# A change to a kernel

A Trainium2 kernel in raw Bass. Each change is traced through the code before it is run; then its result is given, and at the end why.

## The inputs

From the reference program:

~~~python
kernel_name = 'mk_conv_preact_d4_conv_nchw128_r2_4c5b57'
~~~

The reference program's inputs, by name, type and shape:

~~~text
x: float32 [16, 64, 32, 32]
L0_conv_W_in: float32 [128, 64]
L0_conv_conv_w: float32 [64, 1, 4]
L0_conv_conv_b: float32 [64]
L0_conv_W_xproj: float32 [8, 64]
L0_conv_W_dt: float32 [64, 4]
L0_conv_b_dt: float32 [64]
L0_conv_A_log: float32 [64, 2]
L0_conv_D_param: float32 [64]
L0_conv_W_out: float32 [64, 64]
L0_conv_ln_g: float32 [64]
L0_conv_ln_b: float32 [64]
L1_conv_gamma: float32 [64]
L1_conv_beta: float32 [64]
L1_conv_w_lbp: float32 [64, 64, 3, 3]
L1_conv_w_1x1: float32 [64, 64, 1, 1]
L1_conv_b_1x1: float32 [64]
L2_conv_w1: float32 [32, 64]
L2_conv_b1: float32 [32]
L2_conv_a1: float32 []
L2_conv_w2: float32 [32, 64]
L2_conv_b2: float32 [32]
L2_conv_a2: float32 []
L2_conv_wa: float32 [64, 64]
L2_conv_ba: float32 [64]
L2_conv_aa: float32 []
L3_conv_theta_s: float32 [64, 2]
L3_conv_w_dw: float32 [64]
L3_conv_w_pw: float32 [64, 64]
~~~

## The kernel

This version passes the check below. Parts that the changes do not touch are left out, as marked.

~~~python
import numpy as np
import concourse.bass as bass
from concourse import mybir
from concourse.alu_op_type import AluOpType as ALU
from contextlib import ExitStack
F32 = mybir.dt.float32
F32R = mybir.dt.float32r
BF16 = mybir.dt.bfloat16
ACT = mybir.ActivationFunctionType
AX = mybir.AxisListType
P = 128
IMAGES, C, HH, WW = 16, 64, 32, 32
L = HH * WW
HALF = L // 2
PAIRS = IMAGES // 2
STATE = 2
RANK = 4
TAPS = 4
CR = C // 2
CHUNKS = L // P
PW = WW + 2
EPS = 1e-5
MATS = (["winx", "winz"] + ["bc%d" % n for n in range(2 * STATE)] + ["wout", "w11", "wpw", "wa",
        "ba", "e1w", "e2w", "mean64", "pairs", "batch", "ident"] + ["lbp%d" % t for t in range(9)])
COLS = ["cw0", "cw1", "cw2", "cw3", "cb", "bdt", "al0", "al1", "dpar", "lng", "lnb", "gamma",
# ... lines 26 to 36 left out
NPACK = _at
class Chain:
    def __init__(self, eng, sem):
        self.eng, self.sem, self.base, self.k, self.fixed = eng, sem, 0, 0, 0
    def link(self, ins):
        self.k += 1
        ins.then_inc(self.sem, 1)
        self.eng.wait_ge(self.sem, self.base + self.k)
    def enter(self, i, per):
        self.fixed, self.per = self.fixed + self.k, per
        self.base, self.k = self.fixed + i * per, 0
    def leave(self, turns):
        assert self.k == self.per, (self.k, self.per)
        self.fixed += turns * self.per
        self.base, self.k = self.fixed, 0
def need(eng, sem, value):
    if not (isinstance(value, int) and value <= 0):
        eng.wait_ge(sem, value)
def before(p, h):
    return (p, 0) if h else (p - 1, 1)
def after(p, h):
    return (p + 1, 0) if h else (p, 1)
def build(nc, x, pack, out):
    with ExitStack() as ctx:
        def sb(name, shape, dt=F32):
            return ctx.enter_context(nc.sbuf_tensor(name, shape, dt))
        X = sb("X", [P, PAIRS, L])
        W = sb("W", [P, NPACK])
        RA = sb("RA", [P, PAIRS, L])
        RB = sb("RB", [P, 2 * PAIRS * L])
        R = sb("R", [P, 8 * L], F32R)
        WS = sb("WS", [P, 2, 9, P], F32R)
        WDT = sb("WDT", [P, P])
        SM = sb("SM", [P, 512])
        EX = sb("EX", [P, 4 * L])
        MB = sb("MB", [P, 2, CHUNKS, 2], BF16)
        IB = sb("IB", [P, P], BF16)
        PS = ctx.enter_context(nc.psum_tensor("PS", [P, 8, HALF], F32))
        def mat(name, w=P):
            return W[:, OFF[name]:OFF[name] + w]
        def col(name, n=P):
            return W[0:n, OFF[name]:OFF[name] + 1]
        def bank(n):
            return PS[:, n, :]
        def two(n):
            return PS[:, n:n + 2, :].rearrange("p a b -> p (a b)")
        def pair(t, p):
            if isinstance(p, int):
                return t[:, p, :]
            return t[:, bass.ds(p, 1), :].rearrange("p a n -> p (a n)")
        def half(t, p, h):
            if isinstance(p, int):
                return t[:, p, h * HALF:(h + 1) * HALF]
            return t[:, bass.ds(p, 1), h * HALF:(h + 1) * HALF].rearrange("p a n -> p (a n)")
        at = [0]
        def small(*shape):
            n = int(np.prod(shape))
            v = SM[:, at[0]:at[0] + n]
            at[0] += n
            assert at[0] <= 512
            names = "abc"[:len(shape)]
            if len(shape) > 1:
                v = v.rearrange("p (%s) -> p %s" % (" ".join(names), " ".join(names)),
                                **dict(zip(names[:-1], shape)))
            return v
        BST = small(PAIRS, 2, 6)
        MV = small(PAIRS, 2)
        GS = small(PAIRS, 2)
        SQ = small(PAIRS)
        VAR = small(PAIRS)
        MHALF = small(PAIRS)
        SC = small(PAIRS)
        SH = small(PAIRS)
        SB = small(PAIRS)
        TB = small(PAIRS)
        BM = small(2, PAIRS)
        BS = small(2)
        BT = small(8)
        ANEG = small(STATE)
        AEXP = small(STATE)
        OMA = small(2)
        AB = small(2)
        MEANO = small(1)
        MX = small(2, CHUNKS, 2)
        MXX = small(2, CHUNKS)
        EPSC = small(1)
        XS = RA
        ZS = RB[:, 0:PAIRS * L].rearrange("p (a n) -> p a n", a=PAIRS)
        TMP = RB[:, PAIRS * L:2 * PAIRS * L]
        G = [TMP[:, b * L:(b + 1) * L] for b in range(2)]
        AC = [TMP[:, (2 + b) * L:(3 + b) * L] for b in range(2)]
        def temp(n):
            k = [2 * n, 2 * n + 1]
            return [TMP[:, i * HALF:(i + 1) * HALF] if i < 16 else EX[:, (i - 16) * HALF:(i - 15) * HALF]
                    for i in k]
# ... lines 132 to 141 left out
        def padded(n):
            return R[:, n * PW * PW:(n + 1) * PW * PW].rearrange("p (a c) -> p a c", a=PW)
        UH, UL = [padded(0), padded(1)], [padded(2), padded(3)]
        UF = [TMP[:, b * L:(b + 1) * L] for b in range(2)]
        GF = [TMP[:, (2 + b) * L:(3 + b) * L] for b in range(2)]
        YF = [TMP[:, (4 + b) * L:(5 + b) * L] for b in range(2)]
        def inner(u):
            return u[:, 1:HH + 1, 1:WW + 1]
        def stack(b, par, e):
            k = (b * 2 + par) * 2 + e
            return R[:, k * L:(k + 1) * L]
        G3 = RA
        SLOTS = 4
        PT = [[RB[:, (2 * n + par) * L:(2 * n + par + 1) * L] for par in range(2)] for n in range(SLOTS)]
        SA = [[RB[:, (8 + 2 * g + par) * L:(9 + 2 * g + par) * L] for par in range(2)] for g in range(2)]
        V = [RB[:, (12 + b) * L:(13 + b) * L].rearrange("p (c m) -> p c m", c=CHUNKS) for b in range(2)]
        GB = RB[:, 14 * L:15 * L]
        RC = RB[:, 15 * L:16 * L]
        ex = [EX[:, i * HALF:(i + 1) * HALF] for i in range(8)]
        EQ, ER, EF, VT, OT = ex[0:2], ex[2:4], ex[4:6], ex[6], ex[7]
        CG = 16
        D = RB[:, 0:PAIRS * L].rearrange("p (c g) -> p c g", c=C)
        AM = [[RB[:, PAIRS * L + (2 * n + a) * CG * P:PAIRS * L + (2 * n + a + 1) * CG * P]
               .rearrange("p (c m) -> p c m", c=CG) for a in range(2)] for n in range(2)]
        D1 = ex[0:2]
        HATV, HATW = [EX[:, i * HALF:(i + 1) * HALF].rearrange("p (c y) -> p c y", c=CG) for i in (2, 3)]
        E = RA.rearrange("p b n -> p (b n)").rearrange("p (x g c) -> p x g c", g=4, c=C)
# ... lines 169 to 179 left out
        s = {n: ctx.enter_context(nc.semaphore(n)) for n in names}
        x_in = [ctx.enter_context(nc.semaphore("x_in%d" % p)) for p in range(PAIRS)]
# ... lines 182 to 184 left out
        def transposed_out(copy, n):
            q, xb = divmod(n, 8)
            src = bank(n % 4).rearrange("p (x a c) -> p x a c", x=4, a=2)
            dst = D.rearrange("p c (q a x) -> p q x a c", q=2, a=2)[:, q, 4 * xb:4 * xb + 4]
            for a in range(2):
                last = copy(dst[:, :, a], src[:, :, a])
            return last
        def back_out(copy, n):
            q, xb = divmod(n, 8)
            src = bank(n % 4).rearrange("p (x b y) -> p x b y", x=4, b=4)
            dst = S3[:, 4 * q:4 * q + 4, :].rearrange("p b (y x) -> p x b y", x=WW)[:, 4 * xb:4 * xb + 4]
            return copy(dst, src)
        @block.sync
        def _(sp):
            sp.dma_start(W[:, :], pack).then_inc(s["packed"], 16)
            for p in range(PAIRS):
                sp.dma_start(X[:, p, :], xd[:, p, :]).then_inc(x_in[p], 16)
            for p in range(PAIRS):
                sp.wait_ge(s["res_done"], 2 * p + 2)
                sp.dma_start(od[:, p, :], X[:, p, :]).then_inc(s["stored"], 16)
            sp.wait_ge(s["stored"], 16 * PAIRS)
        @block.vector
        def _(v):
# ... lines 208 to 225 left out
            def stats(p, h):
                if isinstance(p, int):
                    return v.bn_stats(BST[:, p, h, :], half(X, p, h))
                return v.bn_stats(BST[:, bass.ds(p, 1), h, :].rearrange("p a k -> p (a k)"), half(X, p, h))
# ... lines 230 to 258 left out
            def taps(p, b):
                v.wait_ge(s["xz_mm"], p + 1)
                need(v, s["silux_done"], p - 1)
                xp = two(4 * b)
                link(v.tensor_scalar(AC[b], xp, col("cw3"), col("cb"), ALU.mult, ALU.add))
                for j in (1, 2, 3):
                    i = v.scalar_tensor_tensor(AC[b][:, j:L], xp[:, 0:L - j], col("cw%d" % (3 - j)),
                                               AC[b][:, j:L], ALU.mult, ALU.add)
                    if j < 3:
                        link(i)
                i.then_inc(s["taps_done"], 1)
# ... lines 270 to 276 left out
            def soft(p, h):
                n = 2 * p + h
                v.wait_ge(s["e_done"], n + 1)
                need(v, s["dt_done"], n - 1)
                v.tensor_scalar(tU[h], tE[h], 1.0, None, ALU.add).then_inc(s["u_done"], 1)
                v.wait_ge(s["dt_mm"], n + 1)
                need(v, s["da_done"], n - 1)
                need(v, s["dtx_done"], n - 1)
                v.tensor_scalar(tM[h], bank(0), col("bdt"), 0.0, ALU.add, ALU.max).then_inc(s["dt_read"], 1)
                v.wait_ge(s["u_done"], n + 1)
                v.scalar_tensor_tensor(tN[h], tU[h], -1.0, tE[h], ALU.add, ALU.subtract)\
                    .then_inc(s["nd_done"], 1)
# ... lines 289 to 309 left out
            def norm(p, h):
                n = 2 * p + h
                v.wait_ge(s["r_done"], n + 1)
                v.tensor_tensor(tR[h], bank(5), tR[h], ALU.mult).then_inc(s["o_read"], 1)
                v.wait_ge(s["o_read"], n + 1)
                v.scalar_tensor_tensor(half(X, p, h), tR[h], col("lng"), half(X, p, h), ALU.mult, ALU.add)\
                    .then_inc(s["blk0_done"], 1)
                v.wait_ge(s["blk0_done"], n + 1)
                return stats(p, h)
            def turn(p, h, lead=True, lag=True):
                scan(p, h)
                if lead:
                    soft(*after(p, h))
                if lag:
                    norm(*before(p, h))
# ... lines 325 to 343 left out
            link(v.tensor_tensor(b1, b1, SQ, ALU.add))
            v.tensor_reduce(BS, BM, AX.X, ALU.add).then_inc(s["stat_ready"], 1)
            v.wait_ge(s["group_mm"], 3)
            link(v.tensor_copy(BT[:, 0:2], PS[:, 7, 0:2]))
# ... lines 348 to 357 left out
            def low(p, b):
                v.wait_ge(s["uh_done"], p + 1)
                need(v, s["conv_mm"], 2 * p - 2)
                v.tensor_tensor(inner(UL[b]), UF[b].rearrange("p (y x) -> p y x", y=HH), inner(UH[b]),
                                ALU.subtract).then_inc(s["ul_done"], 1)
            def relu(p, b):
                v.wait_ge(s["g1_ready"], p + 1)
                need(v, s["w1_mm"], 2 * p - 2)
                for h in range(2):
                    q = slice(h * HALF, (h + 1) * HALF)
                    v.wait_ge(s["conv_mm"], 2 * p + h + 1)
                    v.scalar_tensor_tensor(YF[b][:, q], bank(2 * b + h), 0.0, GF[b][:, q], ALU.max, ALU.add)\
                        .then_inc(s["y1_done"], 1)
            def add1(p, b):
                for h in range(2):
                    v.wait_ge(s["w1_mm"], 2 * p + h + 1)
                    v.scalar_tensor_tensor(half(X, p, h), bank(4 + 2 * b + h), col("b11"), half(X, p, h),
                                           ALU.add, ALU.add).then_inc(s["x1_done"], 1)
                v.wait_ge(s["x1_done"], 2 * p + 2)
                for h in range(2):
                    i = stats(p, h)
                return i
            def turn1(p, b, lead=True, lag=True):
                if lead:
                    low(p + 1, 1 - b)
                relu(p, b)
                if lag:
                    return add1(p - 1, 1 - b)
            low(0, 0)
            turn1(0, 0, lag=False)
            turn1(1, 1)
            with v.Fori(1, PAIRS // 2 - 1) as k:
                turn1(2 * k, 0)
                turn1(2 * k + 1, 1)
            turn1(PAIRS - 2, 0)
            turn1(PAIRS - 1, 1, lead=False)
            link(add1(PAIRS - 1, 1))
            coefs(3)
            for b in range(2):
                for par in range(2):
                    i = v.memset(stack(b, par, 1)[96:98, :].bitcast(F32), -1.0)
            i.then_inc(s["minus_done"], 1)
            def values(q, b):
                for c in range(2):
                    v.wait_ge(s["asm_mm"], 2 * q + c + 1)
                    ba = mat("ba").unsqueeze(1).to_broadcast([P, CHUNKS // 2, P])
                    v.tensor_tensor(VT.rearrange("p (c m) -> p c m", c=CHUNKS // 2),
                                    bank(6 + c).rearrange("p (c m) -> p c m", c=CHUNKS // 2),
                                    ba, ALU.add).then_inc(s["asm_read"], 1)
                    v.wait_ge(s["asm_read"], 2 * q + c + 1)
                    vh = V[b][:, c * 4:c * 4 + 4, :].rearrange("p c m -> p (c m)")
                    v.tensor_scalar(vh, VT, 0.0, col("aa"), ALU.min, ALU.mult).then_inc(s["v_part"], 1)
                    v.wait_ge(s["v_part"], 2 * q + c + 1)
                    v.scalar_tensor_tensor(vh, VT, 0.0, vh, ALU.max, ALU.add).then_inc(s["v_done"], 1)
                    v.wait_ge(s["v_done"], 2 * q + c + 1)
            def operand(q, b, t):
                e, h = divmod(t, 2)
                cols = slice(h * HALF, (h + 1) * HALF)
                for par in range(2):
                    n = 8 * q + 2 * t + par
                    st = stack(b, par, e)
                    v.wait_ge(s["e_read"], n + 1)
                    link(v.scalar_tensor_tensor(EF[par][0:96, :], ER[par][0:96, :], OMA[0:96, e:e + 1],
                                                EQ[par][0:96, :], ALU.mult, ALU.add))
                    v.tensor_copy(st[0:96, cols], EF[par][0:96, :]).then_inc(s["hi_done"], 1)
                    v.wait_ge(s["hi_done"], n + 1)
                    r = slice(64, 96) if e == 0 else slice(32, 64)
                    v.tensor_tensor(st[r, cols], EF[par][r, :], st[r, cols], ALU.subtract)\
                        .then_inc(s["lo_done"], 1)
            def maxima(q, t):
                for par in range(2):
                    for h in range(2):
                        v.wait_ge(s["s_mm"], 32 * q + 4 * t + 2 * par + h + 1)
                        v.tensor_reduce(MX[:, par, t, h:h + 1], bank(2 + h), AX.X, ALU.max)\
                            .then_inc(s["s_read"], 1)
            def max_parts(q):
                v.wait_ge(s["s_read"], 32 * q + 32)
                need(v, s["mrow_mm"], 4 * q)
                link(v.tensor_reduce(MXX, MX, AX.X, ALU.max))
                link(v.tensor_copy(MB[:, :, :, 0], MXX))
                v.tensor_tensor(MB[:, :, :, 1], MXX, MB[:, :, :, 0], ALU.subtract).then_inc(s["m_ready"], 1)
            def finish(p):
                v.wait_ge(s["pv_done"], CHUNKS * (p + 1))
                for h in range(2):
                    n = 2 * p + h
                    v.wait_ge(s["rec_done"], n + 1)
                    v.tensor_tensor(OT, bank(h), RC[:, h * HALF:(h + 1) * HALF], ALU.mult)\
                        .then_inc(s["acc_read"], 1)
                    v.wait_ge(s["acc_read"], n + 1)
                    v.tensor_tensor(half(X, p, h), OT, half(X, p, h), ALU.add).then_inc(s["x2_done"], 1)
                    v.wait_ge(s["x2_done"], n + 1)
                    i = stats(p, h)
                return i
            def attend(p, b, lead=True, lag=True):
                if lag:
                    finish(p - 1)
                if lead:
                    scores(p + 1, 1 - b)
            def scores(q, b):
                values(q, b)
                for t in range(4):
                    operand(q, b, t)
                for t in range(CHUNKS):
                    maxima(q, t)
                max_parts(q)
            scores(0, 0)
            attend(0, 0, lag=False)
            with v.Fori(0, PAIRS // 2 - 1) as k:
                ch.enter(k, 2 * 10)
                attend(2 * k + 1, 1)
                attend(2 * k + 2, 0)
                ch.leave(PAIRS // 2 - 1)
            attend(PAIRS - 1, 1, lead=False)
            link(finish(PAIRS - 1))
            coefs(4)
            v.memset(RB[:, PAIRS * L:PAIRS * L + 2 * CG * P], 0.0).then_inc(s["am_zero"], 1)
            v.wait_ge(s["am_zero"], 2)
            grid = mat("grid", WW).unsqueeze(1).to_broadcast([P, CG, WW])
            def hats(g):
                if g >= 2:
                    v.wait_ge(s["s2_mm"], (g - 1) * CG // 4)
                for a, th in ((0, "thy"), (1, "thx")):
                    tv = mat(th, C)[:, g * CG:(g + 1) * CG].unsqueeze(2).to_broadcast([P, CG, WW])
                    link(v.tensor_tensor(HATV, grid, tv, ALU.add))
                    link(v.tensor_scalar(HATW, HATV, -1.0, 1.0, ALU.mult, ALU.add))
                    link(v.scalar_tensor_tensor(HATW, HATV, 1.0, HATW, ALU.add, ALU.min))
                    for q in range(4):
                        r = slice(32 * q, 32 * q + 32)
                        i = v.tensor_scalar(AM[g % 2][a][r, :, 32 * q:32 * q + 32], HATW[r], 0.0, None, ALU.max)
                    i.then_inc(s["am_ready"], 1)
            hats(0)
# ... lines 489 to 492 left out
            for n in range(16):
                v.wait_ge(s["s1_mm"], n + 1)
                need(v, s["s2_mm"], n - 1)
                v.tensor_copy(D1[n % 2], bank(n % 2)).then_inc(s["s1_copied"], 1)
                if n in (5, 9):
                    hats(2 + n // 9)
# ... lines 499 to 501 left out
            with v.Fori(0, PAIRS // 2) as k:
                for j in range(4):
                    v.wait_ge(s["pw_mm"], 4 * k + j + 1)
                    v.tensor_tensor(half(X, 2 * k + j // 2, j % 2), bank(4 + j),
                                    half(X, 2 * k + j // 2, j % 2), ALU.add).then_inc(s["res_done"], 1)
        @block.scalar
        def _(a):
            act = a.activation
            ch = Chain(a, s["act_step"])
            link = ch.link
            a.wait_ge(s["packed"], 16)
            act(AEXP, W[:, OFF["al0"]:OFF["al0"] + STATE], ACT.Exp).then_inc(s["exp_a"], 1)
            def gates(p, b):
                a.wait_ge(s["xz_mm"], p + 1)
                act(pair(ZS, p), two(4 * b + 2), ACT.Silu).then_inc(s["siluz_done"], 1)
                a.wait_ge(s["taps_done"], p + 1)
                act(pair(XS, p), AC[b], ACT.Silu).then_inc(s["silux_done"], 1)
            with a.Fori(0, PAIRS // 2) as k:
                gates(2 * k, 0)
# ... lines 521 to 523 left out
            def soft(p, h):
                n = 2 * p + h
                a.wait_ge(s["dt_mm"], n + 1)
                need(a, s["nd_done"], n - 1)
                act(tE[h], bank(0), ACT.Abs, bias=col("bdt")).then_inc(s["dta_read"], 1)
                a.wait_ge(s["dta_read"], n + 1)
                act(tE[h], tE[h], ACT.Exp, scale=-1.0).then_inc(s["e_done"], 1)
            def soft_log(p, h):
                n = 2 * p + h
                a.wait_ge(s["nd_done"], n + 1)
                act(tU[h], tU[h], ACT.Ln).then_inc(s["ln_done"], 1)
            def grow(p, h):
                n = 2 * p + h
                a.wait_ge(s["dt_done"], n + 1)
                need(a, s["y_done"], n - 1)
                for j in range(STATE):
                    i = act(tA[h][j], tM[h], ACT.Exp, scale=ANEG[:, j:j + 1])
                i.then_inc(s["da_done"], 1)
            def norm(p, h):
                n = 2 * p + h
                a.wait_ge(s["o_mm"], n + 1)
                need(a, s["v_mm"], n - 1)
                act(tQ[h], bank(5), ACT.Square).then_inc(s["sq_done"], 1)
                a.wait_ge(s["v_mm"], n + 1)
                need(a, s["blk0_done"], n - 1)
                link(act(tR[h], bank(6), ACT.Ln, bias=EPSC))
                act(tR[h], tR[h], ACT.Exp, scale=-0.5).then_inc(s["r_done"], 1)
            def turn(p, h, lead=True, lag=True):
                grow(p, h)
                if lead:
                    soft(*after(p, h))
                if lag:
                    norm(*before(p, h))
                if lead:
                    soft_log(*after(p, h))
            soft(0, 0)
            soft_log(0, 0)
            turn(0, 0, lag=False)
            turn(0, 1)
            with a.Fori(1, PAIRS - 1) as p:
                ch.enter(p - 1, 2)
                turn(p, 0)
                turn(p, 1)
                ch.leave(PAIRS - 2)
            turn(PAIRS - 1, 0)
            turn(PAIRS - 1, 1, lead=False)
            norm(PAIRS - 1, 1)
            def high(p, b):
                a.wait_ge(s["u_ready"], p + 1)
                need(a, s["conv_mm"], 2 * p - 2)
                act(inner(UH[b]), UF[b].rearrange("p (y x) -> p y x", y=HH), ACT.Copy)\
                    .then_inc(s["uh_done"], 1)
            a.wait_ge(s["zero_done"], 1)
            high(0, 0)
            high(1, 1)
            with a.Fori(1, PAIRS // 2) as k:
                high(2 * k, 0)
                high(2 * k + 1, 1)
            a.wait_ge(s["coef_ready"], 4)
            def parts(q, t):
                e = t // 2
                for par in range(2):
                    n = 8 * q + 2 * t + par
                    a.wait_ge(s["e_mm"], n + 1)
                    need(a, s["hi_done"], n - 1)
                    act(EQ[par][0:96, :], PS[0:96, 6 + par, :], ACT.Identity,
                        bias=AB[0:96, e:e + 1], scale=col("a%d" % (e + 1), 96))
                    act(ER[par][0:96, :], PS[0:96, 6 + par, :], ACT.Relu, bias=col("b%d" % (e + 1), 96))\
                        .then_inc(s["e_read"], 1)
            def probs(p, j):
                slot = PT[j % SLOTS]
                n = CHUNKS * p + j
                need(a, s["pv_done"], n - SLOTS + 1)
                need(a, s["add_done"], 6 * p + (-2, -2, -1, 0, 1, 1, 2, 3)[j])
                for par in range(2):
                    for h in range(2):
                        a.wait_ge(s["t_mm"], 4 * n + 2 * par + h + 1)
                        act(slot[par][:, h * HALF:(h + 1) * HALF], bank(4 + h), ACT.Exp)\
                            .then_inc(s["p_ready"], 1)
            def max_rows(q, b):
                for par in range(2):
                    for h in range(2):
                        a.wait_ge(s["mrow_mm"], 4 * q + 2 * par + h + 1)
                        act(stack(b, par, 0)[96:98, h * HALF:(h + 1) * HALF], PS[96:98, 2 + h, :],
                            ACT.Copy).then_inc(s["m_copied"], 1)
            def inverse(p):
                for h in range(2):
                    n = 2 * p + h
                    q = slice(h * HALF, (h + 1) * HALF)
                    a.wait_ge(s["sum_mm"], n + 1)
                    act(RC[:, q], bank(6 + h), ACT.Ln).then_inc(s["sum_read"], 1)
                    a.wait_ge(s["sum_read"], n + 1)
                    act(RC[:, q], RC[:, q], ACT.Exp, scale=-1.0).then_inc(s["rec_done"], 1)
            def attend(p, b, lead=True, lag=True):
                for j in range(CHUNKS):
                    probs(p, j)
                    if j == 0 and lag:
                        inverse(p - 1)
                    if j < 4 and lead:
                        parts(p + 1, j)
                if lead:
                    max_rows(p + 1, 1 - b)
            for t in range(4):
                parts(0, t)
            max_rows(0, 0)
            attend(0, 0, lag=False)
            with a.Fori(0, PAIRS // 2 - 1) as k:
                attend(2 * k + 1, 1)
                attend(2 * k + 2, 0)
            attend(PAIRS - 1, 1, lead=False)
            inverse(PAIRS - 1)
            a.wait_ge(s["coef_ready"], 5)
            for p in (0, 1, 4, 5):
                act(G3[:, p, :], X[:, p, :], ACT.Identity, bias=SH[:, p:p + 1], scale=SC[:, p:p + 1])\
                    .then_inc(s["g3_act"], 1)
            def copy(o, i):
                return act(o, i, ACT.Copy)
            for n in range(0, 16, 2):
                a.wait_ge(s["tr_mm"], n + 1)
                transposed_out(copy, n).then_inc(s["tr_act"], 1)
            for n in range(16):
                a.wait_ge(s["s2_mm"], n + 1)
                act(E[:, :, :, 4 * n:4 * n + 4].rearrange("p x g c -> p c g x"),
                    bank(2 + n % 2).rearrange("p (c g x) -> p c g x", c=4, g=4), ACT.Copy)\
                    .then_inc(s["s2_copied"], 1)
            for n in range(0, 16, 2):
# ... lines 650 to 652 left out
        def _(g):
            ch = Chain(g, s["pool_step"])
            link = ch.link
            def power(turn):
                g.wait_ge(s["var_ready"], turn + 1)
                if turn == 2:
                    g.tensor_tensor(BT[:, 4:5], BT[:, 3:4], MHALF[:, 0:1], ALU.pow).then_inc(s["pow_done"], 1)
                else:
                    g.tensor_tensor(SC, VAR, MHALF, ALU.pow).then_inc(s["pow_done"], 1)
            g.memset(R[:, 0:4 * PW * PW].bitcast(F32), 0.0).then_inc(s["zero_done"], 1)
# ... lines 663 to 670 left out
            def soft(p, h):
                n = 2 * p + h
                g.wait_ge(s["ln_done"], n + 1)
                g.wait_ge(s["dt_read"], n + 1)
                link(g.tensor_tensor(tM[h], tM[h], tU[h], ALU.add))
                g.tensor_tensor(tM[h], tM[h], tN[h], ALU.subtract).then_inc(s["dt_done"], 1)
                g.wait_ge(s["dt_done"], n + 1)
                need(g, s["b_read"], n - 1)
                g.tensor_tensor(tX[h], tM[h], half(XS, p, h), ALU.mult).then_inc(s["dtx_done"], 1)
            def output(p, h):
                n = 2 * p + h
                g.wait_ge(s["hc_done"], n + 1)
                need(g, s["o_mm"], n - 1)
                link(g.tensor_tensor(tY[h], tA[h][0], tA[h][1], ALU.add))
                g.tensor_tensor(tY[h], tY[h], half(ZS, p, h), ALU.mult).then_inc(s["y_done"], 1)
# ... lines 686 to 711 left out
            def normed(q):
                need(g, s["e_mm"], 8 * q)
                g.tensor_scalar(GB, X[:, q, :], SC[:, q:q + 1], SH[:, q:q + 1], ALU.mult, ALU.add)\
                    .then_inc(s["gb_ready"], 1)
            def sums(p, lead=True):
                for j in (1, 2, 3, 5, 6, 7):
                    grp = j // 4
                    g.wait_ge(s["p_ready"], 4 * (CHUNKS * p + j) + 4)
                    if j % 4 == 1:
                        need(g, s["sum_mm"], 2 * p)
                    for par in range(2):
                        first = PT[(j - 1) % SLOTS][par] if j % 4 == 1 else SA[grp][par]
                        i = g.tensor_tensor(SA[grp][par], first, PT[j % SLOTS][par], ALU.add)
                    i.then_inc(s["add_done"], 1)
                    g.wait_ge(s["add_done"], 6 * p + (0, 1, 2, 3, 0, 4, 5, 6)[j])
                    if j == 3 and lead:
                        normed(p + 2)
# ... lines 729 to 739 left out
        def _(t):
            mm = t.matmul
            def group(turn):
                t.wait_ge(s["stat_ready"], turn + 1)
                if turn == 2:
                    i = mm(PS[:, 7, 0:2], mat("batch"), BS)
                else:
                    i = mm(PS[:, 7, 0:2 * PAIRS], mat("pairs"), MV.rearrange("p a b -> p (a b)"))
                i.then_inc(s["group_mm"], 1)
# ... lines 749 to 753 left out
            def project(p, b):
                t.wait_ge(s["g_ready"], p + 1)
                need(t, s["taps_done"], p - 1)
                need(t, s["siluz_done"], p - 1)
                for w, o in (("winx", 0), ("winz", 2)):
                    for h in range(2):
                        i = mm(bank(4 * b + o + h), mat(w), G[b][:, h * HALF:(h + 1) * HALF])
                i.then_inc(s["xz_mm"], 1)
# ... lines 762 to 769 left out
            def dt(p, h):
                n = 2 * p + h
                need(t, s["dt_read"], n)
                need(t, s["dta_read"], n)
                mm(bank(0), WDT[:, :], half(XS, p, h)).then_inc(s["dt_mm"], 1)
            def states(p, h, o):
                n = 2 * p + h
                need(t, s["c_read" if o else "b_read"], n)
                for j in range(STATE):
                    i = mm(bank(1 + 2 * o + j), mat("bc%d" % (2 * o + j)), half(XS, p, h))
                i.then_inc(s["c_mm" if o else "b_mm"], 1)
            def project_out(p, h):
                n = 2 * p + h
                t.wait_ge(s["y_done"], n + 1)
                need(t, s["o_read"], n)
                mm(bank(5), mat("wout"), tY[h]).then_inc(s["o_mm"], 1)
            def variance(p, h):
                n = 2 * p + h
                t.wait_ge(s["sq_done"], n + 1)
                need(t, s["r_done"], n)
                mm(bank(6), mat("mean64"), tQ[h]).then_inc(s["v_mm"], 1)
            def turn(p, h, lead=True, lag=True):
                if lead:
                    dt(*after(p, h))
                if lag:
                    project_out(*before(p, h))
                if lead:
                    states(*after(p, h), 0)
                if lag:
                    variance(*before(p, h))
                if lead:
                    states(*after(p, h), 1)
# ... lines 802 to 816 left out
            def conv(p, b, h):
# ... lines 818 to 820 left out
                need(t, s["y1_done"], 2 * p + h - 3)
                rows = HH // 2
                for n, (w, u) in enumerate(((0, UH), (0, UL), (1, UH))):
                    for tap in range(9):
                        y, xx = divmod(tap, 3)
                        i = mm(PS[:, 2 * b + h, :].rearrange("p (y x) -> p y x", y=rows), WS[:, w, tap, :],
                               u[b][:, h * rows + y:h * rows + y + rows, xx:xx + WW],
                               start=(n == 0 and tap == 0), stop=(n == 2 and tap == 8))
                i.then_inc(s["conv_mm"], 1)
            def pointwise(p, b, h):
                t.wait_ge(s["y1_done"], 2 * p + h + 1)
                mm(bank(4 + 2 * b + h), mat("w11"), YF[b][:, h * HALF:(h + 1) * HALF]).then_inc(s["w1_mm"], 1)
            def turn1(p, b, lag=True):
                conv(p, b, 0)
                conv(p, b, 1)
                if lag:
                    pointwise(p - 1, 1 - b, 0)
                    pointwise(p - 1, 1 - b, 1)
            turn1(0, 0, lag=False)
            turn1(1, 1)
            with t.Fori(1, PAIRS // 2) as k:
# ... lines 842 to 847 left out
            t.wait_ge(s["minus_done"], 1)
            def values(q):
                t.wait_ge(s["gb_ready"], q + 1)
                if not (isinstance(q, int) and q == 0):
                    t.wait_ge(s["e_read"], 8 * q)
                    need(t, s["sum_read"], 2 * q - 2)
                for c in range(CHUNKS):
                    i = mm(PS[:, 6 + c // 4, (c % 4) * P:(c % 4 + 1) * P], GB[:, c * P:(c + 1) * P], mat("wa"))
                    if c % 4 == 3:
                        i.then_inc(s["asm_mm"], 1)
            def operand(q, tile):
                e, h = divmod(tile, 2)
                if tile == 0:
                    t.wait_ge(s["asm_read"], 2 * q + 2)
                else:
                    t.wait_ge(s["e_read"], 8 * q + 2 * tile)
                for par in range(2):
                    r = slice(par * C, (par + 1) * C)
                    mm(PS[0:96, 6 + par, :], W[r, OFF["e1w"] + e * P:OFF["e1w"] + e * P + 96],
                       GB[r, h * HALF:(h + 1) * HALF]).then_inc(s["e_mm"], 1)
            def rows(q, b, tile):
                if tile == 0:
                    t.wait_ge(s["lo_done"], 8 * q + 8)
                    need(t, s["m_copied"], 4 * q)
                for par in range(2):
                    for h in range(2):
                        n = 4 * tile + 2 * par + h
                        if n >= 2:
                            t.wait_ge(s["s_read"], 32 * q + n - 1)
                        mm(bank(2 + h), stack(b, par, 0)[0:96, tile * P:(tile + 1) * P],
                           stack(b, par, 1)[0:96, h * HALF:(h + 1) * HALF]).then_inc(s["s_mm"], 1)
            def max_rows(q):
                t.wait_ge(s["m_ready"], q + 1)
                for par in range(2):
                    for h in range(2):
                        if par:
                            t.wait_ge(s["m_copied"], 4 * q + h + 1)
                        for c in range(4):
                            i = mm(PS[96:98, 2 + h, c * P:(c + 1) * P], MB[:, par, 4 * h + c, :], IB[:, :])
                        i.then_inc(s["mrow_mm"], 1)
            def scores(p, b, j):
                if j == 0:
                    t.wait_ge(s["m_copied"], 4 * p + 4)
                for par in range(2):
                    for h in range(2):
                        n = 4 * (CHUNKS * p + j) + 2 * par + h
                        need(t, s["p_ready"], n - 1)
                        mm(bank(4 + h), stack(b, par, 1)[0:98, j * P:(j + 1) * P],
                           stack(b, par, 0)[0:98, h * HALF:(h + 1) * HALF]).then_inc(s["t_mm"], 1)
            def products(p, b, j):
                n = CHUNKS * p + j
                t.wait_ge(s["p_ready"], 4 * n + 4)
                if j == 0:
                    t.wait_ge(s["v_done"], 2 * p + 2)
                    need(t, s["acc_read"], 2 * p)
                for h in range(2):
                    for par in range(2):
                        i = mm(PS[par * C:(par + 1) * C, h, :], V[b][:, j, par * C:(par + 1) * C],
                               PT[j % SLOTS][par][:, h * HALF:(h + 1) * HALF],
                               start=(j == 0), stop=(j == CHUNKS - 1))
                i.then_inc(s["pv_done"], 1)
            def sums(p):
                t.wait_ge(s["add_done"], 6 * p + 6)
                if isinstance(p, int) and p == PAIRS - 1:
                    t.wait_ge(s["e_read"], 8 * PAIRS)
                else:
                    t.wait_ge(s["e_read"], 8 * p + 16)
                for h in range(2):
                    for grp in range(2):
                        for par in range(2):
                            i = mm(PS[par * C:(par + 1) * C, 6 + h, :], mat("ones", C),
                                   SA[grp][par][:, h * HALF:(h + 1) * HALF], start=(grp == 0), stop=(grp == 1))
                    i.then_inc(s["sum_mm"], 1)
            def attend(p, b, lead=True, lag=True):
                scores(p, b, 0)
                if lag:
                    sums(p - 1)
                if lead:
                    values(p + 1)
                    operand(p + 1, 0)
                for j in range(1, CHUNKS):
                    if j >= 2:
                        products(p, b, j - 2)
                    scores(p, b, j)
                    if lead and j < 4:
                        operand(p + 1, j)
                    if lead and j >= 4:
                        rows(p + 1, 1 - b, 2 * (j - 4))
                        rows(p + 1, 1 - b, 2 * (j - 4) + 1)
                products(p, b, CHUNKS - 2)
                if lead:
                    max_rows(p + 1)
                products(p, b, CHUNKS - 1)
            values(0)
            for tile in range(4):
                operand(0, tile)
            for tile in range(CHUNKS):
                rows(0, 0, tile)
            max_rows(0)
            attend(0, 0, lag=False)
            with t.Fori(0, PAIRS // 2 - 1) as k:
                attend(2 * k + 1, 1)
                attend(2 * k + 2, 0)
            attend(PAIRS - 1, 1, lead=False)
            sums(PAIRS - 1)
            group(4)
            t.wait_ge(s["coef_ready"], 5)
            for n in range(16):
                q, xb = divmod(n, 8)
                if xb == 0:
                    t.wait_ge(s["g3_act"], 2 * q + 2)
                    t.wait_ge(s["g3_pool"], 2 * q + 2)
                if n >= 4:
                    t.wait_ge(s["tr_dve" if n % 2 else "tr_act"], (n - 4) // 2 + 1)
                for c in range(4):
                    xx = 4 * xb + c
                    src = G3[:, 4 * q:4 * q + 4, :].rearrange("p b (y x) -> p x (b y)", x=WW)[:, xx]
                    i = t.transpose(PS[:, n % 4, c * P:(c + 1) * P], src, mat("ident"))
                i.then_inc(s["tr_mm"], 1)
            def shift_y(n):
                if n % 4 == 0:
                    t.wait_ge(s["am_ready"], 2 * (n // 4) + 2)
                need(t, s["s1_copied"], n - 1)
                for c in range(4):
                    ch = 4 * n + c
                    i = mm(PS[:, n % 2, c * P:(c + 1) * P], D[:, ch, :], AM[ch // CG % 2][0][:, ch % CG, :])
                i.then_inc(s["s1_mm"], 1)
            def shift_x(n):
                t.wait_ge(s["s1_copied"], n + 1)
                need(t, s["s2_copied"], n - 1)
                for c in range(4):
                    ch = 4 * n + c
                    i = mm(PS[:, 2 + n % 2, c * P:(c + 1) * P], D1[n % 2][:, c * P:(c + 1) * P],
                           AM[ch // CG % 2][1][:, ch % CG, :])
                i.then_inc(s["s2_mm"], 1)
            t.wait_ge(s["tr_act"], 8)
# ... lines 984 to 990 left out
            for n in range(16):
                q, xb = divmod(n, 8)
                if n >= 4:
                    t.wait_ge(s["bk_dve" if n % 2 else "bk_act"], (n - 4) // 2 + 1)
                for c in range(4):
                    xx = 4 * xb + c
                    src = E[:, xx, 2 * q:2 * q + 2, :].rearrange("p a c -> p (a c)")
                    i = t.transpose(PS[:, n % 4, c * P:(c + 1) * P], src, mat("ident"))
                i.then_inc(s["bk_mm"], 1)
            t.wait_ge(s["bk_act"], 8)
            t.wait_ge(s["bk_dve"], 8)
            for j in range(4):
                mm(bank(4 + j), mat("wpw"), half(S3, j // 2, j % 2)).then_inc(s["pw_mm"], 1)
            with t.Fori(1, PAIRS // 2) as k:
                for j in range(4):
                    t.wait_ge(s["res_done"], 4 * k + j - 3)
                    mm(bank(4 + j), mat("wpw"), half(S3, 2 * k + j // 2, j % 2)).then_inc(s["pw_mm"], 1)
def _packed(w):
    pack = np.zeros((P, NPACK), np.float32)
    def both(name, m):
        for par in range(2):
            o = OFF[name] + par * C
            pack[par * C:(par + 1) * C, o:o + m.shape[1]] = m
    def column(name, v, n=2):
        pack[:n * len(v), OFF[name]] = np.tile(v, n)
# ... lines 1016 to 1024 left out
    pack[:, OFF["ba"]:OFF["ba"] + P] = np.tile(w["L2_conv_ba"], 2)[None]
    for name, m in (("e1w", w["L2_conv_w1"]), ("e2w", w["L2_conv_w2"])):
        pack[:, OFF[name]:OFF[name] + 3 * CR] = np.tile(m.T, (2, 3))
    for t in range(9):
        both("lbp%d" % t, w["L1_conv_w_lbp"][:, :, t // 3, t % 3].T)
    for par in range(2):
# ... lines 1031 to 1055 left out
def kernel(**inputs):
    import concourse.bacc as bacc
    from concourse.bass_utils import run_bass_kernel_spmd
    w = {k: np.asarray(v) for k, v in inputs.items()}
    arrays = {"x": np.ascontiguousarray(w["x"]), "pack": _packed(w)}
    nc = bacc.Bacc("TRN2", target_bir_lowering=False, num_devices=1)
    args = [nc.dram_tensor(n, a.shape, F32, kind="ExternalInput").ap() for n, a in arrays.items()]
    args.append(nc.dram_tensor("out", arrays["x"].shape, F32, kind="ExternalOutput").ap())
    build(nc, *args)
    return run_bass_kernel_spmd(nc, [arrays], core_ids=[0]).results[0]["out"]
~~~

## The check

Each version is built for the chip and then run in the instruction-level simulator with its race detector on. The run must end, and the outputs must be finite and agree with the reference within bounds. A version can fail by a data race, a semaphore race, a deadlock, NaN or inf, wrong values, a read of memory that it has not written, or a refusal by the build. The simulator fills memory that was never written with NaN and refuses most reads of bytes that still belong to an earlier tile. The race detector takes semaphore waits and drains, with what follows from them, as order. Queue order serves between TensorE's matmuls and transposes, except in the row-tile case below; on another engine it does not order a compute instruction's write after an earlier compute instruction's read, whatever the distance. It also counts as data races, when nothing orders them, two engines on one PSUM bank and 32-partition quadrant, reads included; two matmuls from different row tiles of one tiling mode into one bank and quadrant; and two Pool instructions in which different Q7 cores both read or both write the same 16 partitions, the cores being counted from each operand's start partition. A wait on an engine's compute instruction covers its earlier compute instructions. Most reads of SBUF or PSUM bytes last written under another tensor's name are refused, padding included.

## Change 1, to the kernel above

~~~diff
--- before.py
+++ after.py
@@ -424,18 +424,18 @@
                     r = slice(64, 96) if e == 0 else slice(32, 64)
                     v.tensor_tensor(st[r, cols], EF[par][r, :], st[r, cols], ALU.subtract)\
                         .then_inc(s["lo_done"], 1)
-            def maxima(q, t):
-                for par in range(2):
+            def maxima(q, par):
+                for t in range(CHUNKS):
                     for h in range(2):
-                        v.wait_ge(s["s_mm"], 32 * q + 4 * t + 2 * par + h + 1)
+                        v.wait_ge(s["s_mm"], 32 * q + 16 * par + 2 * t + h + 1)
                         v.tensor_reduce(MX[:, par, t, h:h + 1], bank(2 + h), AX.X, ALU.max)\
                             .then_inc(s["s_read"], 1)
-            def max_parts(q):
-                v.wait_ge(s["s_read"], 32 * q + 32)
-                need(v, s["mrow_mm"], 4 * q)
-                link(v.tensor_reduce(MXX, MX, AX.X, ALU.max))
-                link(v.tensor_copy(MB[:, :, :, 0], MXX))
-                v.tensor_tensor(MB[:, :, :, 1], MXX, MB[:, :, :, 0], ALU.subtract).then_inc(s["m_ready"], 1)
+                v.wait_ge(s["s_read"], 32 * q + 16 * par + 16)
+                need(v, s["mrow_mm"], 4 * q - 2 + 2 * par)
+                link(v.tensor_reduce(MXX[:, par], MX[:, par], AX.X, ALU.max))
+                link(v.tensor_copy(MB[:, par, :, 0], MXX[:, par]))
+                v.tensor_tensor(MB[:, par, :, 1], MXX[:, par], MB[:, par, :, 0], ALU.subtract)\
+                    .then_inc(s["m_ready"], 1)
             def finish(p):
                 v.wait_ge(s["pv_done"], CHUNKS * (p + 1))
                 for h in range(2):
@@ -457,13 +457,12 @@
                 values(q, b)
                 for t in range(4):
                     operand(q, b, t)
-                for t in range(CHUNKS):
-                    maxima(q, t)
-                max_parts(q)
+                for par in range(2):
+                    maxima(q, par)
             scores(0, 0)
             attend(0, 0, lag=False)
             with v.Fori(0, PAIRS // 2 - 1) as k:
-                ch.enter(k, 2 * 10)
+                ch.enter(k, 2 * 12)
                 attend(2 * k + 1, 1)
                 attend(2 * k + 2, 0)
                 ch.leave(PAIRS // 2 - 1)
@@ -590,22 +589,21 @@
                         bias=AB[0:96, e:e + 1], scale=col("a%d" % (e + 1), 96))
                     act(ER[par][0:96, :], PS[0:96, 6 + par, :], ACT.Relu, bias=col("b%d" % (e + 1), 96))\
                         .then_inc(s["e_read"], 1)
-            def probs(p, j):
+            def probs(p, j, par):
                 slot = PT[j % SLOTS]
                 n = CHUNKS * p + j
-                need(a, s["pv_done"], n - SLOTS + 1)
-                need(a, s["add_done"], 6 * p + (-2, -2, -1, 0, 1, 1, 2, 3)[j])
-                for par in range(2):
-                    for h in range(2):
-                        a.wait_ge(s["t_mm"], 4 * n + 2 * par + h + 1)
-                        act(slot[par][:, h * HALF:(h + 1) * HALF], bank(4 + h), ACT.Exp)\
-                            .then_inc(s["p_ready"], 1)
-            def max_rows(q, b):
-                for par in range(2):
-                    for h in range(2):
-                        a.wait_ge(s["mrow_mm"], 4 * q + 2 * par + h + 1)
-                        act(stack(b, par, 0)[96:98, h * HALF:(h + 1) * HALF], PS[96:98, 2 + h, :],
-                            ACT.Copy).then_inc(s["m_copied"], 1)
+                if par == 0:
+                    need(a, s["pv_done"], n - SLOTS + 1)
+                    need(a, s["add_done"], 6 * p + (-2, -2, -1, 0, 1, 1, 2, 3)[j])
+                for h in range(2):
+                    a.wait_ge(s["t_mm"], 4 * n + 2 * par + h + 1)
+                    act(slot[par][:, h * HALF:(h + 1) * HALF], bank(4 + h), ACT.Exp)\
+                        .then_inc(s["p_ready"], 1)
+            def max_rows(q, b, par):
+                for h in range(2):
+                    a.wait_ge(s["mrow_mm"], 4 * q + 2 * par + h + 1)
+                    act(stack(b, par, 0)[96:98, h * HALF:(h + 1) * HALF], PS[96:98, 2 + h, :],
+                        ACT.Copy).then_inc(s["m_copied"], 1)
             def inverse(p):
                 for h in range(2):
                     n = 2 * p + h
@@ -615,17 +613,20 @@
                     a.wait_ge(s["sum_read"], n + 1)
                     act(RC[:, q], RC[:, q], ACT.Exp, scale=-1.0).then_inc(s["rec_done"], 1)
             def attend(p, b, lead=True, lag=True):
-                for j in range(CHUNKS):
-                    probs(p, j)
-                    if j == 0 and lag:
+                for n in range(2 * CHUNKS):
+                    probs(p, n // 2, n % 2)
+                    if n == 0 and lag:
                         inverse(p - 1)
-                    if j < 4 and lead:
-                        parts(p + 1, j)
-                if lead:
-                    max_rows(p + 1, 1 - b)
+                    if n in PARTS_AT and lead:
+                        parts(p + 1, PARTS_AT.index(n))
+                    if n == 2 * CHUNKS - 1 and lead:
+                        max_rows(p + 1, 1 - b, 0)
+                        max_rows(p + 1, 1 - b, 1)
+            PARTS_AT = (3, 5, 7, 8)
             for t in range(4):
                 parts(0, t)
-            max_rows(0, 0)
+            for par in range(2):
+                max_rows(0, 0, par)
             attend(0, 0, lag=False)
             with a.Fori(0, PAIRS // 2 - 1) as k:
                 attend(2 * k + 1, 1)
@@ -865,47 +866,49 @@
                     r = slice(par * C, (par + 1) * C)
                     mm(PS[0:96, 6 + par, :], W[r, OFF["e1w"] + e * P:OFF["e1w"] + e * P + 96],
                        GB[r, h * HALF:(h + 1) * HALF]).then_inc(s["e_mm"], 1)
-            def rows(q, b, tile):
-                if tile == 0:
+            def rows(q, b, n):
+                par, tile = divmod(n, CHUNKS)
+                if n == 0:
                     t.wait_ge(s["lo_done"], 8 * q + 8)
                     need(t, s["m_copied"], 4 * q)
-                for par in range(2):
-                    for h in range(2):
-                        n = 4 * tile + 2 * par + h
-                        if n >= 2:
-                            t.wait_ge(s["s_read"], 32 * q + n - 1)
-                        mm(bank(2 + h), stack(b, par, 0)[0:96, tile * P:(tile + 1) * P],
-                           stack(b, par, 1)[0:96, h * HALF:(h + 1) * HALF]).then_inc(s["s_mm"], 1)
-            def max_rows(q):
-                t.wait_ge(s["m_ready"], q + 1)
-                for par in range(2):
-                    for h in range(2):
-                        if par:
-                            t.wait_ge(s["m_copied"], 4 * q + h + 1)
-                        for c in range(4):
-                            i = mm(PS[96:98, 2 + h, c * P:(c + 1) * P], MB[:, par, 4 * h + c, :], IB[:, :])
-                        i.then_inc(s["mrow_mm"], 1)
-            def scores(p, b, j):
+                for h in range(2):
+                    if n:
+                        t.wait_ge(s["s_read"], 32 * q + 2 * n + h - 1)
+                    if n == ROWS_SEEN + 1:
+                        t.wait_ge(s["m_copied"], 4 * q + h + 1)
+                    mm(bank(2 + h), stack(b, par, 0)[0:96, tile * P:(tile + 1) * P],
+                       stack(b, par, 1)[0:96, h * HALF:(h + 1) * HALF]).then_inc(s["s_mm"], 1)
+                if n == ROWS_SEEN:
+                    max_rows(q, 0)
+            def max_rows(q, par):
+                t.wait_ge(s["m_ready"], 2 * q + par + 1)
+                for h in range(2):
+                    if par:
+                        t.wait_ge(s["m_copied"], 4 * q + h + 1)
+                    for c in range(4):
+                        i = mm(PS[96:98, 2 + h, c * P:(c + 1) * P], MB[:, par, 4 * h + c, :], IB[:, :])
+                    i.then_inc(s["mrow_mm"], 1)
+            def scores(p, b, j, par):
                 if j == 0:
-                    t.wait_ge(s["m_copied"], 4 * p + 4)
-                for par in range(2):
-                    for h in range(2):
-                        n = 4 * (CHUNKS * p + j) + 2 * par + h
-                        need(t, s["p_ready"], n - 1)
-                        mm(bank(4 + h), stack(b, par, 1)[0:98, j * P:(j + 1) * P],
-                           stack(b, par, 0)[0:98, h * HALF:(h + 1) * HALF]).then_inc(s["t_mm"], 1)
-            def products(p, b, j):
+                    t.wait_ge(s["m_copied"], 4 * p + 2 + 2 * par)
+                for h in range(2):
+                    n = 4 * (CHUNKS * p + j) + 2 * par + h
+                    need(t, s["p_ready"], n - 1)
+                    mm(bank(4 + h), stack(b, par, 1)[0:98, j * P:(j + 1) * P],
+                       stack(b, par, 0)[0:98, h * HALF:(h + 1) * HALF]).then_inc(s["t_mm"], 1)
+            def products(p, b, j, h):
                 n = CHUNKS * p + j
-                t.wait_ge(s["p_ready"], 4 * n + 4)
-                if j == 0:
+                if h == 0:
+                    t.wait_ge(s["p_ready"], 4 * n + 4)
+                if j == 0 and h == 0:
                     t.wait_ge(s["v_done"], 2 * p + 2)
                     need(t, s["acc_read"], 2 * p)
-                for h in range(2):
-                    for par in range(2):
-                        i = mm(PS[par * C:(par + 1) * C, h, :], V[b][:, j, par * C:(par + 1) * C],
-                               PT[j % SLOTS][par][:, h * HALF:(h + 1) * HALF],
-                               start=(j == 0), stop=(j == CHUNKS - 1))
-                i.then_inc(s["pv_done"], 1)
+                for par in range(2):
+                    i = mm(PS[par * C:(par + 1) * C, h, :], V[b][:, j, par * C:(par + 1) * C],
+                           PT[j % SLOTS][par][:, h * HALF:(h + 1) * HALF],
+                           start=(j == 0), stop=(j == CHUNKS - 1))
+                if h == 1:
+                    i.then_inc(s["pv_done"], 1)
             def sums(p):
                 t.wait_ge(s["add_done"], 6 * p + 6)
                 if isinstance(p, int) and p == PAIRS - 1:
@@ -919,31 +922,33 @@
                                    SA[grp][par][:, h * HALF:(h + 1) * HALF], start=(grp == 0), stop=(grp == 1))
                     i.then_inc(s["sum_mm"], 1)
             def attend(p, b, lead=True, lag=True):
-                scores(p, b, 0)
-                if lag:
-                    sums(p - 1)
+                unit = 0
+                for n in range(2 * CHUNKS + 4):
+                    if n < 2 * CHUNKS:
+                        scores(p, b, n // 2, n % 2)
+                    if n >= 4:
+                        products(p, b, n // 2 - 2, n % 2)
+                    if n == 0 and lag:
+                        sums(p - 1)
+                    if n == 1 and lead:
+                        values(p + 1)
+                    if n in OPERANDS_AT and lead:
+                        operand(p + 1, OPERANDS_AT.index(n))
+                    for _ in range(ROWS_AT.get(n, 0) if lead else 0):
+                        rows(p + 1, 1 - b, unit)
+                        unit += 1
+                assert unit == (2 * CHUNKS if lead else 0)
                 if lead:
-                    values(p + 1)
-                    operand(p + 1, 0)
-                for j in range(1, CHUNKS):
-                    if j >= 2:
-                        products(p, b, j - 2)
-                    scores(p, b, j)
-                    if lead and j < 4:
-                        operand(p + 1, j)
-                    if lead and j >= 4:
-                        rows(p + 1, 1 - b, 2 * (j - 4))
-                        rows(p + 1, 1 - b, 2 * (j - 4) + 1)
-                products(p, b, CHUNKS - 2)
-                if lead:
-                    max_rows(p + 1)
-                products(p, b, CHUNKS - 1)
+                    max_rows(p + 1, 1)
+            OPERANDS_AT = (2, 4, 6, 7)
+            ROWS_AT = {n: 2 for n in range(9, 16)} | {16: 1, 17: 1}
+            ROWS_SEEN = 13
             values(0)
             for tile in range(4):
                 operand(0, tile)
-            for tile in range(CHUNKS):
-                rows(0, 0, tile)
-            max_rows(0)
+            for n in range(2 * CHUNKS):
+                rows(0, 0, n)
+            max_rows(0, 1)
             attend(0, 0, lag=False)
             with t.Fori(0, PAIRS // 2 - 1) as k:
                 attend(2 * k + 1, 1)
~~~

### Trace

1. The hunks in order.
   - Vector `maxima(q, par)`: the scan becomes parity-major. It absorbs `max_parts`, with `m_ready` raised twice per q, and touches MX, MXX, MB, banks 2 and 3, `s_mm`, `s_read`, `mrow_mm`.
   - Vector `scores` and `ch.enter(k, 2 * 12)`.
   - Scalar `probs(p, j, par)` and `max_rows(q, b, par)`, split by parity.
   - Scalar `attend`: 16 steps, with `PARTS_AT`.
   - Tensor `rows`, `max_rows`, `scores`, `products`: finer units on banks 0 to 5.
   - Tensor `attend`: 20 steps, with `OPERANDS_AT`, `ROWS_AT`, `ROWS_SEEN = 13`.

2. Chain count. In the old `scores`, links are 4 tiles × 2 par = 8 in `operand` plus 2 in `max_parts`, which is 10. Now it is 8 + 2 × 2 = 12. `finish` and `values` hold no links. The assertion in `leave` requires k == 24, and two attends with lead give 24. This agrees.

3. `s_mm` numbering. Tensor unit n = 8·par + tile emits h = 0, 1, so its matmul is number 32q + 2n + h + 1 = 32q + 16par + 2t + h + 1. Vector waits for exactly that value. Units total 16 × 2 = 32 per q.

4. Can `rows` overwrite a bank before its reduce? Unit n, half h waits `s_read >= 32q + 2n + h - 1`. The previous read of bank 2+h is for unit n-1, number 2(n-1)+h+1 = 2n+h-1. This matches. For n = 0, `m_copied >= 4q` covers the scalar reads of banks 2 and 3 from the previous q. Vector's last reads of that q preceded `m_ready`, which preceded those `mrow_mm`. Closed.

5. First `max_rows(q, 0)`, issued after unit 13, that is par 1 tile 5. It waits `m_ready >= 2q+1`. Vector raises that after par 0's 16 reduces, needing `s_mm` up to 32q+16, long emitted. The `need(mrow_mm, 4q-2+2par)` for par 0 is 4q-2, and for par 1 is 4q.
   - Does MB[par 0] get overwritten early? MB[:, 0] of q-1 is read by `mrow_mm` numbers 4(q-1)+1 and +2, i.e. 4q-2. Good. MB[:, 1] needs 4q. Good.
   - For par 1, does 4q also need anything from this q? No.

6. Does that max_rows matmul collide with Vector's reads of banks 2 and 3? It writes PS[96:98, 2+h], quadrant 3, and Vector's `tensor_reduce` on `bank(2 + h)` reads all 128 partitions. At the time of issue, unit 13 has written bank 2 (number 2·13+1 = 27) and bank 3 (28), while Vector may still be reducing them. The waits in `max_rows(q, 0)` are only `m_ready >= 2q+1`, raised once 16 reads are done, plus nothing for par 0. Tensor has already waited in unit 13 for `s_read >= 32q + 26 + h - 1`, i.e. 25 then 26. Reads 27 and 28, those of unit 13 itself, are not waited for.

7. Could something else order it? Tensor's unit 13 matmul h = 0 signals `s_mm` 27, and Vector then reduces bank 2 over all partitions into MX[:, 1, 5, 0]. Tensor next issues unit 13 h = 1, and then `max_rows(q, 0)` h = 0, whose four matmuls write PS[96:98, 2, c*128...]. Nothing requires `s_read >= 27`. The h = 1 half of unit 13 waits `s_read >= 26`, the read of unit 12 h = 1. So the write to bank 2 is unordered with read 27.
   - In the old code `max_rows` waited `m_ready >= q+1`, which followed all 32 reads. The new early call loses that.
   - Is partition 96:98 part of the rows output? `rows` uses lhsT columns `tile*P:(tile+1)*P`, 128 wide, so output partitions are 0..127 and the reduce includes quadrant 3. The write therefore also destroys scores 27 and 28 on partitions 96 and 97 if it lands before the read.

8. Is the question closed by `m_ready`? At par 0, `m_ready` = 2q+1 comes after read 16, then two linked ops, then the subtract. Vector then waits `s_mm` 17 onward. That is before reads 17 to 32, so it covers only reads 1 to 16. It does not close the case.

9. Timing check on the first trip. With q = 0 in the preamble, units run n = 0..15 consecutively. Unit 13 h = 0 needs read 25, h = 1 needs read 26. After read 26 Vector starts read 27 on bank 2, while Tensor issues unit 13 h = 1 on bank 3 and then the `max_rows` writes to bank 2 with an already met `m_ready`. The h = 1 matmul and the reduce over 512 columns run side by side. The pair of engines on one bank and quadrant has no ordering wait. The PSUM rule has a TensorE write and a VectorE read on the same bank and quadrant colliding, and the Trainium skill asks for a semaphore guard by bank. This is certain as an unordered pair, on every schedule.

10. After it, unit 14 waits `m_copied >= 4q + h + 1`, which orders its write after the scalar copy, and `s_read` 27 or 28. That guard is for the next unit and not for `max_rows`.

11. Does the scalar side deadlock instead? In the loop, Scalar runs `max_rows(p+1, ., 0)` only after `n == 15` probs. Tensor unit 14 is the first of `ROWS_AT` beyond 14 units: n = 9..15 gives 14 units (0..13), so unit 13 is at step n = 15, then unit 14 at step 16 waits `m_copied`. Scalar's step 15 probs needs `t_mm` for scores 15, issued at the top of step 15, before `rows`. Its `pv_done` need for j = 7 is n - 3, i.e. products through j = 4, issued at steps 12 and 13. Step 17's products need `p_ready` of j = 6, available by then. No cycle. `parts` at n = 3, 5, 7, 8 need `e_mm` from operands at 2, 4, 6, 7; operand at step 4 waits for `e_read` from parts at 3, which follows probs 3, emitted at Tensor's step 3. No cycle.

12. `pv_done`, `p_ready` and `m_copied` values: `scores` j = 0 par 0 waits 4p+2, par 1 waits 4p+4, and Tensor's `max_rows(p+1, 1)` runs at the end of attend, before them. `products` raises `pv_done` once, at h = 1. Accumulations in banks 0 and 1 start at j = 0, as before. The stack rows 96:98 being copied belong to the other b. All consistent.

13. Weighing: the counts and cycle checks close, but `max_rows(q, 0)` writes partitions 96:98 of banks 2 and 3 with no wait on reads 27 and 28 of unit 13. That is met already in the preamble with q = 0, and it is unordered on every schedule, so wrong maxima are only a possible consequence behind it. The forecast is a data race on PSUM banks 2 and 3 between the TensorE write and the VectorE reduce.

Verdict before the run: it fails with a data race (chance of passing: 4 in 100).

### Result

The version failed with a data race.

~~~text
PsumBankConflict: PSUM bank conflict (core 0): DVE READ(PS) and the earlier PE WRITE(PS) both use PSUM bank 2, partitions 96-127, and nothing orders them: the earlier instruction is PE instruction #645 and engine DVE is only synchronized with PE instructions through #640.
Prior Instruction I-3932 :  PE Matmult out=[dt.float32@PS_set+394624:[[4096, 2], [1, 128]]] in=[dt.bfloat16@IB_set:[[128, 128], [1, 128]], dt.bfloat16@MB_set+6:[[32, 128], [1, 2]]] start_tensor_calc=True stop_tensor_calc=True tile_size=(128, 32) tile_position=(0, 96)  update:S[mrow_mm]++1
Current Instruction I-856 : DVE TensorReduce wait:S[s_mm]>=27 out=[dt.float32@SM_set+245:[[512, 128], [1, 1]]] in=[dt.float32@PS_set+1024:[[4096, 128], [1, 512]]] op=AluOpType.max axis=AxisListType.X  update:S[s_read]++1
~~~

## Trying a fix

Steps 6 and 7 found it: PE #645 is `max_rows(q, 0)` writing bank 2, and DVE's read waiting for `s_mm` 27 is unit 13's. A repair can make each half wait for that unit's read of its bank, 27 or 28 past `32 * q`.

~~~diff
--- before.py
+++ after.py
@@ -886,4 +886,6 @@
                     if par:
                         t.wait_ge(s["m_copied"], 4 * q + h + 1)
+                    else:
+                        t.wait_ge(s["s_read"], 32 * q + 2 * ROWS_SEEN + h + 1)
                     for c in range(4):
                         i = mm(PS[96:98, 2 + h, c * P:(c + 1) * P], MB[:, par, 4 * h + c, :], IB[:, :])
~~~

Each parity-0 write now follows the last reduce of its bank; unit 14 already waits for Scalar's copy, and parity 1 has all 32 reads behind `m_ready`. The new wait could deadlock, but reads 27 and 28 need only matmuls already issued and `mrow_mm` of the previous q. Chain count and buffer reuse close on recount. The remaining risk is a second conflict hidden behind the first, in the finer interleaving. Chance of passing: 90 in 100.

The patched version passed the check.

The run confirms that the wait closes the conflict and shows no further fault; the patched version was not run on a chip. The patch cures the fault: the first parity's early `max_rows` stays, and the overlap of its writes with unit 13's two reduces is given up. Unit 14 already waits for both reads, so the order is not excessive.

## Why change 1 failed

The deciding rule is the check's bank rule, which the Trainium skill's PSUM page also states: two engines on one bank and quadrant at the same time collide, reads included, and the check counts the pair when nothing orders it. The old `max_rows` waited `m_ready >= q+1`, raised after all 32 reads, and that protected these lines.

A chip would be harmed if the two overlap, with error 1004 and mostly wrong read data; a write that lands wholly before the reduce replaces scores on partitions 96 and 97 instead. In bank 2 overlap is likely, by inference, since only unit 13's second matmul stands between the matmul that the reduce waits for and the write.

The trace in hindsight. The forecast was right. Steps 6 to 9 decided it, and they hold. The result settles that the unordered pair occurs.

Step 11 is false at "products through j = 4, issued at steps 12 and 13": `pv_done >= n - SLOTS + 1` is 8p + 4 for j = 7, so products through j = 3 are needed, the last of them issued at steps 10 and 11. That wait is made in step 14's `probs`, at `par == 0`; step 15's has none of its own. Its finding of no cycle stands, and the patched version runs to the end.

To carry over. When a change moves a PSUM access earlier or weakens the wait before it, list the other engines' reads and writes of that bank and quadrant that may still be outstanding at the new place, those of the latest unit included, and find the order that covers each.
